# A change to a kernel

A Trainium2 kernel in raw Bass. Each change is traced through the code before it is run; then its result is given, and at the end why.

## The inputs

From the reference program:

~~~python
kernel_name = 'mk_cond_resid_d4_seqx_r2_8cd747'
~~~

The reference program's inputs, by name, type and shape:

~~~text
x: float32 [8, 512, 512]
cond_1024: float32 [8, 512]
mask_Bx1x1xS_ff0: float32 [8, 1, 1, 512]
L0_cond_w_W: float32 [1024, 1024]
L0_cond_w_b: float32 [1024]
L0_cond_wx_W: float32 [512, 512]
L0_cond_wx_b: float32 [512]
L0_cond_wh_W: float32 [512, 512]
L0_cond_wh_b: float32 [512]
L1_cond_Wx: float32 [512, 512]
L1_cond_Wh: float32 [512, 512]
L1_cond_b: float32 [512]
L2_cond_Wx: float32 [512, 512]
L2_cond_Wh: float32 [512, 512]
L2_cond_b: float32 [512]
L3_cond_c_attn_w: float32 [512, 1536]
L3_cond_c_attn_b: float32 [1536]
L3_cond_c_proj_w: float32 [512, 512]
L3_cond_c_proj_b: float32 [512]
L3_cond_uk_w: float32 [512, 512]
L3_cond_uk_b: float32 [512]
L3_cond_uv_w: float32 [512, 512]
L3_cond_uv_b: float32 [512]
~~~

## The kernel

This version passes the check below. Parts that the changes do not touch are left out, as marked.

~~~python
from contextlib import ExitStack
import concourse.bass as bass
from concourse import mybir
F32 = mybir.dt.float32
ALU = mybir.AluOpType
ACT = mybir.ActivationFunctionType
AX = mybir.AxisListType
P = 128
B, T, D = 8, 512, 512
KC = D // P
CH = 16
NCH = T // CH
N = CH * B
ROUNDS = NCH + 4
G0 = 3 * KC
XW = G0 + KC
SLOTS = 2
BIAS_ROWS = [("w_b", 8), ("wh_b", 4), ("wx_b", 4), ("b1", 4), ("b2", 4),
             ("qkv_b", 12), ("proj_b", 4), ("uk_b", 4), ("uv_b", 4)]
BIAS_AT = {}
_at = 0
for _name, _n in BIAS_ROWS:
    BIAS_AT[_name] = _at
    _at += _n
NBIAS = _at
def fills_of(m):
    out = []
    if -1 <= m < NCH - 1:
        out += [(0, g) for g in range(G0)]
    if 0 <= m - 1 < NCH:
        out += [(1, g) for g in range(KC)]
    if 0 <= m - 3 < NCH:
        out += [(2, g) for g in range(KC)]
    return out
def plan(m):
    fills = fills_of(m)
    n = len(fills)
    by_step = [fills[n * s // CH:n * (s + 1) // CH] for s in range(CH)]
    chunk_ops = [[] for _ in range(CH)]
    if m < NCH - 1:
        chunk_ops[0].append(("stage", 0, m + 1))
    at = 1
    for layer, c in ((1, m - 1), (2, m - 3)):
        if 0 <= c < NCH:
            chunk_ops[at].append(("add", layer - 1, c))
            chunk_ops[at + 1].append(("stage", layer, c))
        at += 2
    if 0 <= m - 5 < NCH:
        chunk_ops[at].append(("add", 2, m - 5))
    layers = [l for l, c in ((0, m - 2), (1, m - 4)) if 0 <= c < NCH]
    return {"scan0": 0 <= m < NCH, "scan12": layers, "fills": by_step, "chunk_ops": chunk_ops}
class Mem:
    pass
def clear_signals(nc, mem):
    nc.all_engine_barrier(sems_to_clear=mem.sem_range)
def scan_rounds(nc, mem, sems, first, times):
    plans = [plan(first), plan(first + 1)]
    steps = [(u, t) for u in range(2) for t in range(CH)]
    S = len(steps)
    if times > 1:
        with nc.Fori(0, times) as i:
            scan_block(nc, mem, sems, plans, steps, S, first, i)
            clear_signals(nc, mem)
    else:
        scan_block(nc, mem, sems, plans, steps, S, first, None)
        clear_signals(nc, mem)
def scan_block(nc, mem, sems, plans, steps, S, first, i):
    s = sems
    X, stage, h0, h12, xw0, xw12 = mem.X, mem.stage, mem.h0, mem.h12, mem.xw0, mem.xw12
    def counts(per_step):
        out = [0]
        for u, t in steps:
            out.append(out[-1] + per_step(u, t))
        return out
    n0 = counts(lambda u, t: int(plans[u]["scan0"]))
    n12 = counts(lambda u, t: int(bool(plans[u]["scan12"])))
    nfill = counts(lambda u, t: len(plans[u]["fills"][t]))
    nchunk = counts(lambda u, t: len(plans[u]["chunk_ops"][t]))
    staged = {}
    q = 0
    for u, t in steps:
        for kind, layer, c in plans[u]["chunk_ops"][t]:
            q += 1
            if kind == "stage":
                staged[u, layer] = q
    last_fill = {}
    q = 0
    for u, t in steps:
        for layer, g in plans[u]["fills"][t]:
            q += 1
            last_fill[u, layer] = q
    half = nfill[CH]
    def before(u, t):
        return (u, t - 1) if t else (1 - u, CH - 1)
    with nc.Block(no_gpsimd_drain=True) as block:
        @block.tensor
        def _(pe):
            def main0(n, u, t):
                if n0[n]:
                    pe.wait_ge(s.h0_new, n0[n])
                us, ts = before(u, t)
                for k in range(KC):
                    for j in range(KC):
                        mm = pe.matmul(mem.ps0[32 * j:32 * j + B, 0:G0 // KC * P],
                                       h0[:, us, k, ts, :], mem.wh0[:, k, j, :],
                                       start=(k == 0), stop=(k == KC - 1))
                mm.then_inc(s.main0_done, 1)
            def main12(n, u, t, ks):
                if n12[n] and ks[0] == 0:
                    pe.wait_ge(s.h12_new, n12[n])
                us, ts = before(u, t)
                for k in ks:
                    for l in plans[u]["scan12"]:
                        for j in range(2):
                            at = 32 * (2 * l + j)
                            mm = pe.matmul(mem.ps12[at:at + B, 0:2 * P],
                                           h12[:, us, l, k, ts, :],
                                           mem.wh12[:, l, k, 2 * P * j:2 * P * (j + 1)],
                                           start=(k == 0), stop=(k == KC - 1))
                if ks[-1] == KC - 1:
                    mm.then_inc(s.main12_done, 1)
            fill = 0
            for n, (u, t) in enumerate(steps):
                p = plans[u]
                if p["scan0"]:
                    main0(n, u, t)
                if p["scan12"]:
                    main12(n, u, t, (0, 1))
                if p["scan0"]:
                    pe.wait_ge(s.rows0_copied, n0[n] + 1)
                    for g in range(G0 // KC):
                        mm = pe.transpose(mem.tp0[:, g * P:(g + 1) * P],
                                          mem.rows0[:, g * P:(g + 1) * P], mem.ident[:, :])
                    mm.then_inc(s.turned0, 1)
                if p["scan12"]:
                    main12(n, u, t, (2, 3))
                for layer, g in p["fills"][t]:
                    pe.wait_ge(s.chunk_op, staged[u, layer])
                    if fill >= 2:
                        pe.wait_ge(s.fill_kept, fill - 1)
                    w = mem.wx[layer]
                    for k in range(KC):
                        mm = pe.matmul(mem.fillps[fill % 2][:, 0:N], w[:, k, g * P:(g + 1) * P],
                                       stage[layer][:, k, :], start=(k == 0), stop=(k == KC - 1))
                    mm.then_inc(s.fill_done, 1)
                    fill += 1
                if p["scan12"]:
                    pe.wait_ge(s.rows12_copied, n12[n] + 1)
                    for g in range(2):
                        mm = pe.transpose(mem.tp12[:, g * P:(g + 1) * P],
                                          mem.rows12[:, g * P:(g + 1) * P], mem.ident[:, :])
                    mm.then_inc(s.turned12, 1)
        @block.scalar
        def _(act):
            def tanh12(n, u, t):
                act.wait_ge(s.pre12, n12[n] + 1)
                ls = plans[u]["scan12"]
                l0, l1 = 2 * ls[0], 2 * ls[-1] + 2
                nc.scalar.activation(
                    h12[:, u, :, :, t, :].rearrange("p l (j g) b -> p g (l j) b", g=2)[:, :, l0:l1, :],
                    mem.sum12[:, :, l0:l1, :], ACT.Tanh).then_inc(s.h12_new, 1)
            for n, (u, t) in enumerate(steps):
                p = plans[u]
                if n:
                    v, w = steps[n - 1]
                    if plans[v]["scan12"]:
                        tanh12(n - 1, v, w)
                if n == CH and p["scan12"] and nchunk[CH]:
                    act.wait_ge(s.chunk_op, nchunk[CH])
                if p["scan0"]:
                    act.wait_ge(s.main0_done, n0[n] + 1)
                    nc.scalar.copy(mem.rows0[:, :], mem.ps0[:, 0:G0 // KC * P]).then_inc(s.rows0_copied, 1)
                    act.wait_ge(s.pre0, n0[n] + 1)
                    nc.scalar.activation(mem.gates0[:, :, :], mem.pre0[:, 0:2 * KC, :],
                                         ACT.Sigmoid).then_inc(s.gates0, 1)
                    act.wait_ge(s.memory0, n0[n] + 1)
                    nc.scalar.activation(mem.tanh0[:, :, :], mem.mem0[:, :, :],
                                         ACT.Tanh).then_inc(s.tanh0, 1)
                if p["scan12"]:
                    act.wait_ge(s.main12_done, n12[n] + 1)
                    nc.scalar.copy(mem.rows12[:, :], mem.ps12[:, 0:2 * P]).then_inc(s.rows12_copied, 1)
            u, t = steps[-1]
            if plans[u]["scan12"]:
                tanh12(S - 1, u, t)
        @block.vector
        def _(dve):
            kept = [0]
            def pre12(n, u, t):
                ls = plans[u]["scan12"]
                l0, l1 = 2 * ls[0], 2 * ls[-1] + 2
                dve.wait_ge(s.turned12, n12[n] + 1)
                nc.vector.tensor_tensor(
                    mem.sum12[:, :, l0:l1, :],
                    mem.tp12[:, 0:2 * P].rearrange("p (g j c) -> p g j c", g=2, j=4)[:, :, l0:l1, 0:B],
                    xw12[:, u, :, :, t, :].rearrange("p l (j g) b -> p g (l j) b", g=2)[:, :, l0:l1, :],
                    ALU.add).then_inc(s.pre12, 1)
            def keep_fills(u, t):
                for layer, g in plans[u]["fills"][t]:
                    kept[0] += 1
                    dve.wait_ge(s.fill_done, kept[0])
                    if layer == 0:
                        at = g if g < 2 * KC else g + KC
                        dst = xw0[:, 1 - u, at, :, :]
                        bias = BIAS_AT["w_b"] + g if g < 2 * KC else BIAS_AT["wx_b"] + g - 2 * KC
                    else:
                        dst = xw12[:, 1 - u, layer - 1, g, :, :]
                        bias = BIAS_AT[f"b{layer}"] + g
                    nc.vector.tensor_scalar(
                        dst, mem.fillps[(kept[0] - 1) % 2][:, 0:N].rearrange("p (t b) -> p t b", b=B),
                        mem.biasT[:, bias:bias + 1], None, ALU.add).then_inc(s.fill_kept, 1)
            for n, (u, t) in enumerate(steps):
                p = plans[u]
                if n:
                    v, w = steps[n - 1]
                    if plans[v]["scan12"]:
                        pre12(n - 1, v, w)
                    keep_fills(v, w)
                if n == CH and half:
                    dve.wait_ge(s.fill_kept, half)
                if p["scan0"]:
                    dve.wait_ge(s.turned0, n0[n] + 1)
                    nc.vector.tensor_tensor(
                        mem.pre0[:, :, :],
                        mem.tp0[:, 0:G0 // KC * P].rearrange("p (g c) -> p g c", c=32)[:, :, 0:B],
                        xw0[:, u, 0:G0, t, :], ALU.add).then_inc(s.pre0, 1)
                    dve.wait_ge(s.gates0, n0[n] + 1)
                    nc.vector.tensor_tensor(mem.gated0[:, :, :], mem.gates0[:, 0:KC, :],
                                            mem.pre0[:, 2 * KC:G0, :], ALU.mult).then_inc(s.gated0, 1)
                    dve.wait_ge(s.gated0, n0[n] + 1)
                    nc.vector.tensor_tensor(mem.mem0[:, :, :], mem.gated0[:, :, :],
                                            xw0[:, u, G0:XW, t, :], ALU.add).then_inc(s.memory0, 1)
                    dve.wait_ge(s.tanh0, n0[n] + 1)
                    dve.wait_ge(s.blend0, 2 * n0[n] + 2)
                    nc.vector.tensor_tensor(mem.fresh0[:, :, :], mem.keep0[:, :, :],
                                            mem.tanh0[:, :, :], ALU.mult).then_inc(s.fresh0, 1)
                    dve.wait_ge(s.fresh0, n0[n] + 1)
                    nc.vector.tensor_tensor(h0[:, u, :, t, :], mem.fresh0[:, :, :],
                                            mem.held0[:, :, :], ALU.add).then_inc(s.h0_new, 1)
            u, t = steps[-1]
            if plans[u]["scan12"]:
                pre12(S - 1, u, t)
            keep_fills(u, t)
        @block.gpsimd
        def _(pool):
            def x_chunk(c):
                if i is None:
                    return X[:, :, :, c * CH:(c + 1) * CH]
                return X[:, :, :, bass.ds(i * (2 * CH) + c * CH, CH)]
            done = 0
            for n, (u, t) in enumerate(steps):
                p = plans[u]
                for kind, layer, c in p["chunk_ops"][t]:
                    if kind == "stage":
                        if done:
                            pool.wait_ge(s.chunk_op, done)
                        if u and (0, layer) in last_fill:
                            pool.wait_ge(s.fill_done, last_fill[0, layer])
                        nc.gpsimd.tensor_copy(
                            stage[layer][:, :, :].rearrange("p k (t b) -> p k b t", b=B),
                            x_chunk(c)).then_inc(s.chunk_op, 1)
                    else:
                        if u:
                            if layer == 0:
                                pool.wait_ge(s.h0_new, n0[CH])
                            else:
                                pool.wait_ge(s.h12_new, n12[CH])
                        ring = h0[:, 1 - u, :, :, :] if layer == 0 else h12[:, 1 - u, layer - 1, :, :, :]
                        nc.gpsimd.tensor_tensor(x_chunk(c), x_chunk(c),
                                                ring.rearrange("p k t b -> p k b t"),
                                                ALU.add).then_inc(s.chunk_op, 1)
                    done += 1
                if p["scan0"]:
                    us, ts = before(u, t)
                    if n0[n]:
                        pool.wait_ge(s.h0_new, n0[n])
                    pool.wait_ge(s.gates0, n0[n] + 1)
                    nc.gpsimd.tensor_scalar(mem.keep0[:, :, :], mem.gates0[:, KC:2 * KC, :],
                                            -1.0, 1.0, ALU.mult, ALU.add).then_inc(s.blend0, 1)
                    nc.gpsimd.tensor_tensor(mem.held0[:, :, :], mem.gates0[:, KC:2 * KC, :],
                                            h0[:, us, :, ts, :], ALU.mult).then_inc(s.blend0, 1)
def add_last_chunk(nc, mem):
    with nc.Block(no_gpsimd_drain=True) as block:
        @block.gpsimd
        def _(pool):
            last = mem.X[:, :, :, T - CH:T]
            nc.gpsimd.tensor_tensor(last, last,
                                    mem.h12[:, (NCH - 1) % 2, 1, :, :, :].rearrange("p k t b -> p k b t"), ALU.add)
def setup(nc, mem, sems, a):
    s = sems
    NT = T // P
    tiles = [(b, tc) for b in range(B) for tc in range(NT)]
    loads = []
    for k in range(KC):
        rows = slice(k * P, (k + 1) * P)
        hrows = slice(D + k * P, D + (k + 1) * P)
        for g, src in enumerate((a["w_W"][hrows, 0:D], a["w_W"][hrows, D:2 * D], a["wh_W"][rows, :])):
            loads.append((mem.wh0[:, k, :, g * P:(g + 1) * P], src.rearrange("p (j c) -> p j c", c=P)))
        loads.append((mem.wx[0][:, k, 0:2 * D], a["w_W"][rows, :]))
# ... lines 299 to 304 left out
    XR = 4
    with nc.Block(no_gpsimd_drain=True) as block:
        @block.sync
        def _(sp):
            sp.dma_start(mem.cond_rows[0:B, :], a["cond"]).then_inc(s.small_in, 16)
            for name, n in BIAS_ROWS:
                at = BIAS_AT[name]
                sp.dma_start(mem.bias_rows[at:at + n, :],
                             a[names[name]].rearrange("(r c) -> r c", c=P)).then_inc(s.small_in, 16)
            for q, (b, tc) in enumerate(tiles):
                if q >= XR:
                    sp.wait_ge(s.x_turned, q - XR + 1)
                sp.dma_start(mem.xrows[:, q % XR, :],
                             a["x"][b, tc * P:(tc + 1) * P, :]).then_inc(s.x_in[q % XR], 16)
        @block.scalar
        def _(act):
            for dst, src in loads:
                act.dma_start(dst, src).then_inc(s.weights_in, 16)
            for q, (b, tc) in enumerate(tiles):
                if q % 2:
                    act.wait_ge(s.x_turned, q + 1)
                    nc.scalar.copy(mem.X[:, :, b, tc * P:(tc + 1) * P],
                                   mem.xps[q % 2][:, :].rearrange("p (k t) -> p k t", k=KC)).then_inc(s.x_kept1, 1)
            act.wait_ge(s.weights_in, 16 * len(loads))
        @block.gpsimd
        def _(pool):
            nc.gpsimd.memset(mem.ident[:, :], 0.0).then_inc(s.ident, 1)
            pool.wait_ge(s.ident, 1)
            nc.gpsimd.affine_select(out=mem.ident[:, :], in_=mem.ident[:, :], compare_op=ALU.not_equal,
                                    fill=1.0, base=0, pattern=[[-1, P]],
                                    channel_multiplier=1).then_inc(s.ident, 1)
            nc.gpsimd.memset(mem.xw0[:, :, G0 - KC:G0, :, :], 0.0).then_inc(s.zeroed, 1)
            pool.wait_ge(s.x_kept0, len(tiles) // 2)
            pool.wait_ge(s.x_kept1, len(tiles) // 2)
            nc.gpsimd.tensor_copy(mem.stage[0][:, :, :].rearrange("p k (t b) -> p k b t", b=B),
                                  mem.X[:, :, :, 0:CH]).then_inc(s.chunk_op, 1)
        @block.tensor
        def _(pe):
            pe.wait_ge(s.ident, 2)
            pe.wait_ge(s.small_in, 16 * (1 + len(BIAS_ROWS)))
            for k in range(KC):
                pe.transpose(mem.fillps[0][:, B * k:B * (k + 1)],
                             mem.cond_rows[0:B, k * P:(k + 1) * P], mem.ident[0:B, 0:B])
            pe.transpose(mem.fillps[1][:, 0:NBIAS], mem.bias_rows[0:NBIAS, :],
                         mem.ident[0:NBIAS, 0:NBIAS]).then_inc(s.small_turned, 1)
            for q in range(len(tiles)):
                pe.wait_ge(s.x_in[q % XR], 16 * (q // XR + 1))
                if q >= 2:
                    pe.wait_ge(s.x_kept0 if q % 2 == 0 else s.x_kept1, q // 2)
                for k in range(KC):
                    mm = pe.transpose(mem.xps[q % 2][:, k * P:(k + 1) * P],
                                      mem.xrows[:, q % XR, k * P:(k + 1) * P], mem.ident[:, :])
                mm.then_inc(s.x_turned, 1)
            pe.wait_ge(s.weights_in, 16 * len(loads))
            pe.wait_ge(s.chunk_op, 1)
            pe.wait_ge(s.small_kept, 1)
            for f, (layer, g) in enumerate(fills_of(-1)):
                if f >= 2:
                    pe.wait_ge(s.fill_kept, f - 1)
                for k in range(KC):
                    mm = pe.matmul(mem.fillps[f % 2][:, 0:N], mem.wx[0][:, k, g * P:(g + 1) * P],
                                   mem.stage[0][:, k, :], start=(k == 0), stop=(k == KC - 1))
                mm.then_inc(s.fill_done, 1)
        @block.vector
        def _(dve):
            nc.vector.memset(mem.ps0[:, :], 0.0)
            nc.vector.memset(mem.ps12[:, :], 0.0)
            dve.wait_ge(s.small_turned, 1)
            nc.vector.tensor_copy(mem.biasT[:, :], mem.fillps[1][:, 0:NBIAS]).then_inc(s.bias_kept, 1)
            cond = mem.fillps[0][:, 0:B * KC].rearrange("p (k b) -> p k b", b=B)
            nc.vector.tensor_copy(mem.h0[:, 1, :, CH - 1, :], cond)
            nc.vector.tensor_copy(mem.h12[:, 1, 0, :, CH - 1, :], cond)
            nc.vector.tensor_copy(mem.h12[:, 1, 1, :, CH - 1, :], cond)
            nc.vector.tensor_copy(mem.condT[:, :, :], cond).then_inc(s.small_kept, 1)
            dve.wait_ge(s.bias_kept, 1)
            dve.wait_ge(s.zeroed, 1)
            for slot in range(SLOTS):
                for g in range(KC):
                    at = BIAS_AT["wh_b"] + g
                    addend = mem.xw0[:, slot, G0 - KC + g, :, :]
                    nc.vector.tensor_scalar(addend, addend, mem.biasT[:, at:at + 1], None, ALU.add)
            for q, (b, tc) in enumerate(tiles):
                if q % 2 == 0:
                    dve.wait_ge(s.x_turned, q + 1)
                    nc.vector.tensor_copy(mem.X[:, :, b, tc * P:(tc + 1) * P],
                                          mem.xps[q % 2][:, :].rearrange("p (k t) -> p k t", k=KC)).then_inc(s.x_kept0, 1)
            for f, (layer, g) in enumerate(fills_of(-1)):
                dve.wait_ge(s.fill_done, f + 1)
                at = g if g < 2 * KC else g + KC
                bias = BIAS_AT["w_b"] + g if g < 2 * KC else BIAS_AT["wx_b"] + g - 2 * KC
                nc.vector.tensor_scalar(mem.xw0[:, 0, at, :, :],
                                        mem.fillps[f % 2][:, 0:N].rearrange("p (t b) -> p t b", b=B),
                                        mem.biasT[:, bias:bias + 1], None, ALU.add).then_inc(s.fill_kept, 1)
HG = 4
HPG = 4
HD = P // HPG
QC = T // P
UNITS = HG * QC
RING = 3
LAG = 2
PER_TURN = [4, 2, 1, 1]
TURNS = [HPG // n + 1 for n in PER_TURN]
EXTRAS = 2
FAR = 32
MASK_OUT = -10000.0
FAR_DOWN = -1.0e30
LOWEST = -3.0e38
TRI = [0, P, 3 * P, 6 * P, 10 * P]
def attention_setup(nc, mem, sems, a):
    s = sems
    uk_rows, uv_rows = mem.probsT[:, 0, :, :], mem.probsT[:, 1, :, :]
    ukT, uvT = mem.probsT[:, 2, :, :], mem.probsT[:, 3, :, :]
    turns = [(rows, dst, o, k) for rows, dst in ((uk_rows, ukT), (uv_rows, uvT)) for k in range(KC) for o in range(KC)]
    NTURN = len(turns) // KC
    with nc.Block(no_gpsimd_drain=True) as block:
        @block.sync
        def _(sp):
            sp.dma_start(uk_rows, a["uk_w"].rearrange("(o p) n -> p o n", p=P)).then_inc(s.image_in, 16)
            sp.dma_start(uv_rows, a["uv_w"].rearrange("(o p) n -> p o n", p=P)).then_inc(s.image_in, 16)
            sp.dma_start(mem.row_biases[0:1, 0, :],
                         a["qkv_b"][2 * D:3 * D].rearrange("(o n) -> o n", o=1)).then_inc(s.small_in, 16)
            sp.dma_start(mem.row_biases[0:1, 1, :],
                         a["proj_b"].rearrange("(o n) -> o n", o=1)).then_inc(s.small_in, 16)
            sp.dma_start(mem.w_qkv[:, :, :], a["qkv_w"].rearrange("(k p) n -> p k n", p=P)).then_inc(s.weights_in, 16)
            sp.dma_start(mem.w_proj[:, :, :], a["proj_w"].rearrange("(k p) n -> p k n", p=P)).then_inc(s.weights_in, 16)
            sp.wait_ge(s.weights_in, 32)
        @block.gpsimd
        def _(pool):
            nc.gpsimd.memset(mem.ones[:, :], 1.0).then_inc(s.ident, 1)
            nc.gpsimd.memset(mem.drop_masked[:, :], 0.0).then_inc(s.zeroed, 1)
            nc.gpsimd.memset(mem.drop_kept[:, :], LOWEST).then_inc(s.zeroed, 1)
            pool.wait_ge(s.zeroed, 2)
            nc.gpsimd.affine_select(out=mem.drop_masked[:, :], in_=mem.drop_masked[:, :],
                                    compare_op=ALU.is_ge, fill=FAR_DOWN, base=0,
                                    pattern=[[-1, P]], channel_multiplier=1).then_inc(s.zeroed, 1)
            nc.gpsimd.affine_select(out=mem.drop_kept[:, :], in_=mem.drop_kept[:, :],
                                    compare_op=ALU.is_ge, fill=0.0, base=0,
                                    pattern=[[-1, P]], channel_multiplier=1).then_inc(s.zeroed, 1)
            nc.gpsimd.memset(mem.probs_extra[:, :], 0.0)
            nc.gpsimd.memset(mem.head_wide[:, :], 0.0).then_inc(s.head_wide, 1)
            nc.gpsimd.memset(mem.k_image[:, :, :, :], 0.0).then_inc(s.image_zero, 1)
            nc.gpsimd.memset(mem.v_image[:, :, :, :], 0.0).then_inc(s.image_zero, 1)
        @block.tensor
        def _(pe):
            pe.wait_ge(s.ident, 1)
            pe.wait_ge(s.small_in, 32)
            for q in range(2):
                mm = pe.matmul(mem.banks[q][:, :], mem.ones[0:1, :], mem.row_biases[0:1, q, :],
                               start=True, stop=True)
            mm.then_inc(s.rows_made, 1)
            pe.wait_ge(s.head_wide, 2)
            pe.transpose(mem.banks[6][:, 0:P], mem.head_wide[:, :], mem.ident[:, :]).then_inc(s.head_turned, 1)
            pe.wait_ge(s.image_in, 32)
            for q in range(NTURN):
                if q >= 2:
                    pe.wait_ge(s.turn_kept, q - 1)
                for r in range(KC):
                    rows, dst, o, k = turns[q * KC + r]
                    mm = pe.transpose(mem.banks[2 + q % 2][:, o * P:(o + 1) * P],
                                      rows[:, o, k * P:(k + 1) * P], mem.ident[:, :])
                mm.then_inc(s.turned, 1)
            pe.wait_ge(s.turn_kept, NTURN)
            for q, wT in enumerate((ukT, uvT)):
                for o in range(KC):
                    for k in range(KC):
                        mm = pe.matmul(mem.banks[4 + q][:, B * o:B * (o + 1)],
                                       wT[:, k, o * P:(o + 1) * P], mem.condT[:, k, :],
                                       start=(k == 0), stop=(k == KC - 1))
            mm.then_inc(s.image_made, 1)
        @block.vector
        def _(dve):
            nc.vector.memset(mem.head_rows[:, :], 0.0).then_inc(s.head_zero, 1)
            dve.wait_ge(s.head_zero, 1)
            dve.wait_ge(s.head_wide, 1)
            for g in range(HPG):
                nc.vector.memset(mem.head_rows[HD * g:HD * (g + 1), g:g + 1], 1.0)
                ins = nc.vector.memset(mem.head_wide[HD * g:HD * (g + 1), :].rearrange("p (q c) -> p q c", q=QC)[:, :, EXTRAS * g], 1.0)
            ins.then_inc(s.head_wide, 1)
            nc.vector.memset(mem.tail_sum[:, :], 0.0)
            dve.wait_ge(s.head_turned, 1)
            nc.vector.tensor_copy(mem.head_block[:, :], mem.banks[6][:, 0:P])
            dve.wait_ge(s.rows_made, 1)
            for q in range(2):
                nc.vector.tensor_copy(mem.bias_tiles[:, q, :], mem.banks[q][:, :])
            for q in range(NTURN):
                dve.wait_ge(s.turned, q + 1)
                _, dst, _, k = turns[q * KC]
                nc.vector.tensor_copy(dst[:, k, :], mem.banks[2 + q % 2][:, :]).then_inc(s.turn_kept, 1)
            dve.wait_ge(s.image_made, 1)
            dve.wait_ge(s.image_zero, 2)
            for q, (dst, name) in enumerate(((mem.k_image, "uk_b"), (mem.v_image, "uv_b"))):
                for hg in range(HG):
                    for g in range(HPG):
                        rows = slice(HD * g, HD * (g + 1))
                        col = BIAS_AT[name] + hg
                        nc.vector.tensor_scalar(dst[rows, :, hg, g], mem.banks[4 + q][rows, B * hg:B * (hg + 1)],
                                                mem.biasT[rows, col:col + 1], None, ALU.add)
            at = BIAS_AT["qkv_b"]
            nc.vector.tensor_scalar(mem.q_bias[:, :], mem.biasT[:, at:at + HG], HD ** -0.5, None, ALU.mult)
def attention_pair(nc, mem, sems, a, out, pair):
# ... lines 505 to 520 left out
    PRODUCTS = len(place)
    HEADS = HPG * UNITS
    TURNED = turned_by[-1]
    def batch(u):
        return bass.ds(pair * 2 + u, 1)
    def group_ended(i):
        v = i - LAG
        return units[v][0] if 0 <= v < UNITS and units[v][1] == QC - 1 else None
    with nc.Block(no_gpsimd_drain=True) as block:
        @block.sync
        def _(sp):
            for u in range(2):
                if u:
                    sp.wait_ge(s.rows_made, u)
                sp.dma_start(mem.mask_row[0:1, :], a["mask"][batch(u), :]).then_inc(s.small_in, 16)
            for u in range(2):
                for tc in range(QC):
                    sp.wait_ge(s.out_rows, QC * u + tc + 1)
                    sp.dma_start(out[batch(u), tc * P:(tc + 1) * P, :].rearrange("o t n -> (o t) n"),
                                 mem.out_rows[:, tc % 2, :]).then_inc(s.out_sent[tc % 2], 16)
            sp.wait_ge(s.out_sent[0], 16 * QC)
            sp.wait_ge(s.out_sent[1], 16 * QC)
# ... lines 543 to 575 left out
            def scores(i):
                hg, qc = units[i]
                n = P * (qc + 1)
                pe.wait_ge(s.queries_alone, UNITS * u + i + 1)
                for g in range(HPG):
                    if i:
                        pe.wait_ge(s.scores_read, HEADS * u + HPG * (i - 1) + g + 1)
                    pe.matmul(mem.banks[g][:, 0:n], mem.q_alone[:, i % 2, g, :],
                              mem.kT[:, hg % 2, 0:n], start=True, stop=True).then_inc(s.scores_done, 1)
# ... lines 585 to 673 left out
        @block.scalar
        def _(act):
            def exps(i):
                n = P * (units[i][1] + 1)
                act.wait_ge(s.maxima_ready, UNITS * u + i + 1)
                nc.scalar.activation(mem.probs[:, i % RING, :, 0], mem.neg_max[:, i % RING, :], ACT.Exp,
                                     bias=mem.masked_max[:, 0:1])
                for g in range(HPG):
                    row = mem.probs[:, i % RING, g, 1:EXTRAS + n]
                    nc.scalar.activation(row, row, ACT.Exp, bias=mem.neg_max[:, i % RING, g:g + 1],
                                         accum_out=mem.sums[:, i % RING, g:g + 1]).then_inc(s.exps_done, 1)
            def keep_turn(v):
                hg, qc = units[v]
                if qc == 0 and (u or hg):
                    act.wait_ge(s.weighed, HG * u + hg)
                n, per = qc + 1, PER_TURN[qc]
                for r in range(TURNS[qc]):
                    q = turned_by[v] + r
                    act.wait_ge(s.turned, TURNED * u + q + 1)
                    bank = mem.banks[4 + q % 2]
                    if r < HPG // per:
                        nc.scalar.copy(mem.probsT[:, per * r:per * (r + 1), 0:n, qc * P:(qc + 1) * P],
                                       bank[:, 0:per * n * P].rearrange("p (h k q) -> p h k q", h=per, k=n)).then_inc(s.turn_kept, 1)
                    else:
                        rows = slice(FAR * qc, FAR * qc + EXTRAS * HPG)
                        nc.scalar.copy(mem.probs_extra[rows, qc * P:(qc + 1) * P],
                                       bank[rows, 0:P]).then_inc(s.turn_kept, 1)
            for u in range(2):
                if u:
                    act.wait_ge(s.projecting, 2 * u)
                nc.scalar.copy(mem.xT[:, :, :], mem.X[:, :, batch(u), :].rearrange("p k o t -> p k (o t)")).then_inc(s.x_in_place, 1)
                act.wait_ge(s.masked_ready, u + 1)
                for qc in range(QC - 1):
                    nc.scalar.activation(mem.hidden_rows[:, qc, (qc + 1) * P:T], mem.masked_all[:, (qc + 1) * P:T], ACT.Exp,
                                         bias=mem.neg_masked[:, 0:1], accum_out=mem.tail_sum[:, qc:qc + 1])
                nc.scalar.activation(mem.hidden_col[:, :], mem.masked_col[:, :], ACT.Exp,
                                     bias=mem.neg_masked[:, 0:1]).then_inc(s.hidden_exp, 1)
                for i in range(UNITS + LAG):
                    if 1 <= i <= UNITS:
                        exps(i - 1)
                    if i >= LAG:
                        keep_turn(i - LAG)
        @block.vector
        def _(dve):
# ... lines 718 to 770 left out
            def normalise(i):
# ... lines 772 to 774 left out
                nc.vector.scalar_tensor_tensor(out=mem.sums[:, slot, :], in0=mem.probs[:, slot, :, 0],
                                               scalar=mem.tail_sum[:, qc:qc + 1], in1=mem.sums[:, slot, :],
                                               op0=ALU.mult, op1=ALU.add).then_inc(s.scales, 1)
                dve.wait_ge(s.scales, 2 * UNITS * u + 2 * i + 1)
                nc.vector.reciprocal(mem.scales[:, slot, :], mem.sums[:, slot, :]).then_inc(s.scales, 1)
# ... lines 780 to 789 left out
            for u in range(2):
                dve.wait_ge(s.rows_made, u + 1)
                nc.vector.tensor_scalar(mem.masked_all[:, :], mem.banks[7][:, :], MASK_OUT, None,
                                        ALU.add).then_inc(s.mask_made, 1)
                nc.vector.tensor_copy(mem.mask_all[:, :], mem.banks[7][:, :]).then_inc(s.mask_made, 1)
                nc.vector.tensor_scalar(mem.masked_col[:, :], mem.banks[4][:, 0:QC], MASK_OUT, None, ALU.add)
# ... lines 796 to 800 left out
                for qc in range(QC):
# ... lines 802 to 806 left out
                    ins = nc.vector.tensor_tensor(mem.replacing[:, qc, :], mem.masked_all[:, n:n + P],
                                                  mem.drop_kept[:, :], ALU.add)
                ins.then_inc(s.addends_ready, 1)
                dve.wait_ge(s.addends_ready, u + 1)
# ... lines 811 to 817 left out
                for kc in range(1, QC):
                    dst = mem.hidden_w[:, kc - 1, :].rearrange("p (q g e) -> p q g e", q=QC, e=EXTRAS)[:, 0:kc, 0:HPG, 0]
                    nc.vector.tensor_copy(dst, mem.hidden_col[:, kc:kc + 1].unsqueeze(2).to_broadcast([P, kc, HPG]))
                dve.wait_ge(s.image_kept, u + 1)
                for i in range(UNITS + LAG + 2):
# ... lines 823 to 826 left out
                    if i < UNITS:
                        for job in at_step[i]:
                            keep(u, *job)
                    elif u == 0 and i < UNITS + len(early):
                        keep(1, *early[i - UNITS])
                    hg = group_ended(i - 1) if i else None
                    if hg is not None:
                        dve.wait_ge(s.weighed, HG * u + hg + 1)
                        nc.vector.tensor_copy(mem.attnT[:, hg, :], mem.banks[7][:, :]).then_inc(s.weighed_kept, 1)
                for tc in range(QC):
# ... lines 837 to 839 left out
                    nc.vector.tensor_tensor(mem.out_rows[:, tc % 2, :], mem.banks[tc][:, :],
                                            mem.bias_tiles[:, 1, :], ALU.add).then_inc(s.out_rows, 1)
        @block.gpsimd
        def _(pool):
            def queries_alone(i):
                hg, qc = units[i]
                pool.wait_ge(s.product_kept, PRODUCTS * u + place["q", hg] + 1)
                if i >= 2:
                    pool.wait_ge(s.scores_done, HEADS * u + HPG * (i - 1))
                nc.gpsimd.tensor_tensor(mem.q_alone[:, i % 2, :, :],
                                        mem.qT[:, qc * P:(qc + 1) * P].unsqueeze(1).to_broadcast([P, HPG, P]),
                                        mem.head_rows[:, :].unsqueeze(2).to_broadcast([P, HPG, P]),
                                        ALU.mult).then_inc(s.queries_alone, 1)
            for u in range(2):
                if u:
                    pool.wait_ge(s.product_done, PRODUCTS * u)
                nc.gpsimd.tensor_copy(mem.k_image_b[:, :, :], mem.k_image[:, batch(u), :, :].rearrange("p o h g -> p (o h) g")).then_inc(s.image_b, 1)
                if u:
                    pool.wait_ge(s.projecting, 2 * u)
                nc.gpsimd.memset(mem.widened[:, :, :], 0.0).then_inc(s.wide_zero, 1)
                pool.wait_ge(s.wide_zero, u + 1)
                nc.gpsimd.tensor_copy(
                    mem.v_image_wide[:, :, :].rearrange("p h (q g e) -> p h q g e", q=QC, e=EXTRAS)[:, :, :, 0:HPG, 1],
                    mem.v_image[:, batch(u), :, :].rearrange("p o h g -> p (o h) g").unsqueeze(2).to_broadcast([P, HG, QC, HPG])).then_inc(s.image_b, 1)
                for i in range(UNITS):
                    queries_alone(i)
class Signals:
    def __init__(self, sem):
        self.all = []
        def new(name):
            self.all.append(sem(name))
            return self.all[-1]
        self.small_in = new("small_in")
        self.weights_in = new("weights_in")
# ... lines 874 to 880 left out
        self.x_kept1 = new("x_kept1")
        self.h0_new = new("h0_new")
        self.h12_new = new("h12_new")
        self.main0_done = new("main0_done")
        self.main12_done = new("main12_done")
# ... lines 886 to 888 left out
        self.turned12 = new("turned12")
        self.pre0 = new("pre0")
        self.pre12 = new("pre12")
        self.gates0 = new("gates0")
        self.gated0 = new("gated0")
        self.memory0 = new("memory0")
        self.tanh0 = new("tanh0")
        self.blend0 = new("blend0")
        self.fresh0 = new("fresh0")
        self.fill_done = new("fill_done")
        self.fill_kept = new("fill_kept")
        self.chunk_op = new("chunk_op")
        self.image_in = new("image_in")
        self.rows_made = new("rows_made")
# ... lines 903 to 935 left out
def build(nc, a, out):
    mem = Mem()
    with ExitStack() as ctx:
        def sb(stack, name, shape):
            return stack.enter_context(nc.sbuf_tensor(name, shape, F32))
        def bank(name):
            return ctx.enter_context(nc.psum_tensor(name, [P, 512], F32))
        sems = Signals(lambda name: ctx.enter_context(nc.semaphore(name)))
        nums = [x.num for x in sems.all]
        assert nums == list(range(nums[0], nums[0] + len(nums)))
        mem.sem_range = range(nums[0], nums[-1] + 1)
        banks = [bank(f"bank{q}") for q in range(8)]
        mem.ps0, mem.ps12, mem.tp0, mem.tp12 = banks[0:4]
        mem.fillps = banks[4:6]
        mem.xps = banks[6:8]
        mem.X = sb(ctx, "X", [P, KC, B, T])
        mem.ident = sb(ctx, "ident", [P, P])
        mem.biasT = sb(ctx, "biasT", [P, NBIAS])
        mem.condT = sb(ctx, "condT", [P, KC, B])
        mem.banks = banks
        with ExitStack() as scan:
            mem.h0 = sb(scan, "h0", [P, SLOTS, KC, CH, B])
            mem.h12 = sb(scan, "h12", [P, SLOTS, 2, KC, CH, B])
            mem.wh0 = sb(scan, "wh0", [P, KC, KC, G0 // KC * P])
            mem.wx = [sb(scan, "wx0", [P, KC, 3 * D]), sb(scan, "wx1", [P, KC, D]), sb(scan, "wx2", [P, KC, D])]
            mem.wh12 = sb(scan, "wh12", [P, 2, KC, D])
            mem.xw0 = sb(scan, "xw0", [P, SLOTS, XW, CH, B])
            mem.xw12 = sb(scan, "xw12", [P, SLOTS, 2, KC, CH, B])
            mem.stage = [sb(scan, f"stage{l}", [P, KC, N]) for l in range(3)]
            mem.rows0 = sb(scan, "rows0", [P, G0 // KC * P])
            mem.rows12 = sb(scan, "rows12", [P, 2 * P])
            mem.pre0 = sb(scan, "pre0_sb", [P, G0, B])
            mem.gates0 = sb(scan, "gates0_sb", [P, 2 * KC, B])
            mem.gated0 = sb(scan, "gated0_sb", [P, KC, B])
            mem.mem0 = sb(scan, "mem0", [P, KC, B])
            mem.tanh0 = sb(scan, "tanh0_sb", [P, KC, B])
            mem.keep0 = sb(scan, "keep0", [P, KC, B])
            mem.held0 = sb(scan, "held0", [P, KC, B])
            mem.fresh0 = sb(scan, "fresh0_sb", [P, KC, B])
            mem.sum12 = sb(scan, "sum12", [P, 2, 4, B])
            with ExitStack() as load:
                mem.xrows = sb(load, "xrows", [P, 4, D])
                mem.bias_rows = sb(load, "bias_rows", [P, P])
                mem.cond_rows = sb(load, "cond_rows", [P, D])
                setup(nc, mem, sems, a)
                clear_signals(nc, mem)
            m = 0
            while m < ROUNDS:
                times = (NCH - 2 - m) // 2 if m == 6 else 1
                scan_rounds(nc, mem, sems, m, times)
                m += 2 * times
            add_last_chunk(nc, mem)
            clear_signals(nc, mem)
        mem.w_qkv = sb(ctx, "w_qkv", [P, KC, 3 * D])
        mem.w_proj = sb(ctx, "w_proj", [P, KC, D])
        mem.bias_tiles = sb(ctx, "bias_tiles", [P, 2, D])
        mem.drop_masked = sb(ctx, "drop_masked", [P, P])
        mem.drop_kept = sb(ctx, "drop_kept", [P, P])
        mem.ones = sb(ctx, "ones", [P, P])
        mem.k_image = sb(ctx, "k_image", [P, B, HG, HPG])
        mem.v_image = sb(ctx, "v_image", [P, B, HG, HPG])
        mem.head_rows = sb(ctx, "head_rows", [P, HPG])
        mem.q_bias = sb(ctx, "q_bias", [P, HG])
        mem.probsT = sb(ctx, "probsT", [P, HPG, QC, T])
        mem.xT = sb(ctx, "xT", [P, KC, T])
        mem.row_biases = mem.xT[:, 0:2, :]
        mem.probs_extra = sb(ctx, "probs_extra", [P, T])
        mem.head_block = sb(ctx, "head_block", [P, P])
        mem.tail_sum = sb(ctx, "tail_sum", [P, QC])
        mem.head_wide = mem.xT[:, 2, 0:P]
        mem.q_alone = sb(ctx, "q_alone", [P, 2, HPG, P])
        attention_setup(nc, mem, sems, a)
        clear_signals(nc, mem)
        mem.qT = sb(ctx, "qT", [P, T])
        mem.kT = sb(ctx, "kT", [P, 2, T])
        mem.v = sb(ctx, "v", [P, QC, D])
        mem.attnT = sb(ctx, "attnT", [P, HG, T])
        mem.probs = sb(ctx, "probs", [P, RING, HPG, EXTRAS + T])
        mem.extras = sb(ctx, "extras", [P, RING, HPG * EXTRAS])
        mem.mask_row = sb(ctx, "mask_row", [P, T])
        mem.mask_all = mem.v[:, 0, :]
        mem.widened = mem.attnT[:, 0:2, :]
        mem.v_image_wide = mem.attnT[:, 0, :].rearrange("p (h c) -> p h c", h=HG)
        mem.hidden_w = mem.attnT[:, 1, 0:(QC - 1) * P].rearrange("p (k c) -> p k c", k=QC - 1)
        mem.hidden_rows = mem.probs[:, RING - 1, :, :]
        mem.masked_all = mem.attnT[:, 3, :]
        mem.hidden_v = mem.attnT[:, 3, :]
        mem.masked_col = sb(ctx, "masked_col", [P, QC])
        mem.hidden_col = sb(ctx, "hidden_col", [P, QC])
        mem.neg_masked = sb(ctx, "neg_masked", [P, 1])
        mem.masked_max = sb(ctx, "masked_max", [P, 1])
        mem.addends = sb(ctx, "addends", [P, TRI[-1]])
        mem.replacing = sb(ctx, "replacing", [P, QC, P])
        mem.image_scores = sb(ctx, "image_scores", [P, 2, HPG * QC])
        mem.k_image_b = sb(ctx, "k_image_b", [P, HG, HPG])
        mem.v_extra = sb(ctx, "v_extra", [P, HG, P])
        mem.maxima = sb(ctx, "maxima", [P, RING, HPG])
        mem.top = sb(ctx, "top_sb", [P, HPG])
        mem.neg_max = sb(ctx, "neg_max", [P, RING, HPG])
        mem.sums = sb(ctx, "sums", [P, RING, HPG])
        mem.scales = sb(ctx, "scales_sb", [P, RING, HPG])
        mem.out_rows = mem.probs[:, 0:1, 0:2, 0:T].rearrange("p r g t -> p (r g) t")
# ... lines 1038 to 1040 left out
_INPUTS = {"x": "x", "cond": "cond_1024", "mask": "mask_Bx1x1xS_ff0",
# ... lines 1042 to 1047 left out
def kernel(**inputs):
# ... lines 1049 to 1054 left out
    for short, name in _INPUTS.items():
        v = _np.ascontiguousarray(inputs[name])
        arrays[f"in_{name}_dram"] = v
        args[short] = nc.dram_tensor(f"in_{name}_dram", v.shape, _mybir.dt.from_np(v.dtype), kind="ExternalInput").ap()
    args["mask"] = args["mask"].rearrange("b o1 o2 t -> (b o1 o2) t")
    out = nc.dram_tensor("out_0_dram", (8, 512, 512), _mybir.dt.float32, kind="ExternalOutput").ap()
    build(nc, args, out)
    r = _run(nc, [arrays], core_ids=[0])
    return r.results[0]["out_0_dram"]
~~~

## The check

Each version is built for the chip and then run in the instruction-level simulator with its race detector on. The run must end, and the outputs must be finite and agree with the reference within bounds. A version can fail by a data race, a semaphore race, a deadlock, NaN or inf, wrong values, a read of memory that it has not written, or a refusal by the build. The simulator fills memory that was never written with NaN and refuses most reads of bytes that still belong to an earlier tile.

## Change 1, to the kernel above

~~~diff
--- before.py
+++ after.py
@@ -8,13 +8,15 @@
 P = 128
 B, T, D = 8, 512, 512
 KC = D // P
-CH = 16
+CH = 8
 NCH = T // CH
 N = CH * B
 ROUNDS = NCH + 4
 G0 = 3 * KC
 XW = G0 + KC
 SLOTS = 2
+PER_BLOCK = 4
+RAMP = 8
 BIAS_ROWS = [("w_b", 8), ("wh_b", 4), ("wx_b", 4), ("b1", 4), ("b2", 4),
              ("qkv_b", 12), ("proj_b", 4), ("uk_b", 4), ("uv_b", 4)]
 BIAS_AT = {}
@@ -35,7 +37,8 @@
 def plan(m):
     fills = fills_of(m)
     n = len(fills)
-    by_step = [fills[n * s // CH:n * (s + 1) // CH] for s in range(CH)]
+    late = 0 if m < NCH - 1 else 3
+    by_step = [[]] * late + [fills[n * s // (CH - late):n * (s + 1) // (CH - late)] for s in range(CH - late)]
     chunk_ops = [[] for _ in range(CH)]
     if m < NCH - 1:
         chunk_ops[0].append(("stage", 0, m + 1))
@@ -54,8 +57,8 @@
 def clear_signals(nc, mem):
     nc.all_engine_barrier(sems_to_clear=mem.sem_range)
 def scan_rounds(nc, mem, sems, first, times):
-    plans = [plan(first), plan(first + 1)]
-    steps = [(u, t) for u in range(2) for t in range(CH)]
+    plans = [plan(first + u) for u in range(PER_BLOCK)]
+    steps = [(u, t) for u in range(PER_BLOCK) for t in range(CH)]
     S = len(steps)
     if times > 1:
         with nc.Fori(0, times) as i:
@@ -89,9 +92,8 @@
         for layer, g in plans[u]["fills"][t]:
             q += 1
             last_fill[u, layer] = q
-    half = nfill[CH]
     def before(u, t):
-        return (u, t - 1) if t else (1 - u, CH - 1)
+        return (u % 2, t - 1) if t else (1 - u % 2, CH - 1)
     with nc.Block(no_gpsimd_drain=True) as block:
         @block.tensor
         def _(pe):
@@ -119,7 +121,6 @@
                                            start=(k == 0), stop=(k == KC - 1))
                 if ks[-1] == KC - 1:
                     mm.then_inc(s.main12_done, 1)
-            fill = 0
             for n, (u, t) in enumerate(steps):
                 p = plans[u]
                 if p["scan0"]:
@@ -134,16 +135,15 @@
                     mm.then_inc(s.turned0, 1)
                 if p["scan12"]:
                     main12(n, u, t, (2, 3))
-                for layer, g in p["fills"][t]:
+                if n >= 2 and p["fills"][t] and nfill[n - 1]:
+                    pe.wait_ge(s.fill_kept, nfill[n - 1])
+                for f, (layer, g) in enumerate(p["fills"][t]):
                     pe.wait_ge(s.chunk_op, staged[u, layer])
-                    if fill >= 2:
-                        pe.wait_ge(s.fill_kept, fill - 1)
                     w = mem.wx[layer]
                     for k in range(KC):
-                        mm = pe.matmul(mem.fillps[fill % 2][:, 0:N], w[:, k, g * P:(g + 1) * P],
+                        mm = pe.matmul(mem.fillps[n % 2][:, f * N:(f + 1) * N], w[:, k, g * P:(g + 1) * P],
                                        stage[layer][:, k, :], start=(k == 0), stop=(k == KC - 1))
                     mm.then_inc(s.fill_done, 1)
-                    fill += 1
                 if p["scan12"]:
                     pe.wait_ge(s.rows12_copied, n12[n] + 1)
                     for g in range(2):
@@ -157,7 +157,7 @@
                 ls = plans[u]["scan12"]
                 l0, l1 = 2 * ls[0], 2 * ls[-1] + 2
                 nc.scalar.activation(
-                    h12[:, u, :, :, t, :].rearrange("p l (j g) b -> p g (l j) b", g=2)[:, :, l0:l1, :],
+                    h12[:, u % 2, :, :, t, :].rearrange("p l (j g) b -> p g (l j) b", g=2)[:, :, l0:l1, :],
                     mem.sum12[:, :, l0:l1, :], ACT.Tanh).then_inc(s.h12_new, 1)
             for n, (u, t) in enumerate(steps):
                 p = plans[u]
@@ -165,8 +165,8 @@
                     v, w = steps[n - 1]
                     if plans[v]["scan12"]:
                         tanh12(n - 1, v, w)
-                if n == CH and p["scan12"] and nchunk[CH]:
-                    act.wait_ge(s.chunk_op, nchunk[CH])
+                if n and t == 0 and p["scan12"] and nchunk[n]:
+                    act.wait_ge(s.chunk_op, nchunk[n])
                 if p["scan0"]:
                     act.wait_ge(s.main0_done, n0[n] + 1)
                     nc.scalar.copy(mem.rows0[:, :], mem.ps0[:, 0:G0 // KC * P]).then_inc(s.rows0_copied, 1)
@@ -184,7 +184,6 @@
                 tanh12(S - 1, u, t)
         @block.vector
         def _(dve):
-            kept = [0]
             def pre12(n, u, t):
                 ls = plans[u]["scan12"]
                 l0, l1 = 2 * ls[0], 2 * ls[-1] + 2
@@ -192,21 +191,21 @@
                 nc.vector.tensor_tensor(
                     mem.sum12[:, :, l0:l1, :],
                     mem.tp12[:, 0:2 * P].rearrange("p (g j c) -> p g j c", g=2, j=4)[:, :, l0:l1, 0:B],
-                    xw12[:, u, :, :, t, :].rearrange("p l (j g) b -> p g (l j) b", g=2)[:, :, l0:l1, :],
+                    xw12[:, u % 2, :, :, t, :].rearrange("p l (j g) b -> p g (l j) b", g=2)[:, :, l0:l1, :],
                     ALU.add).then_inc(s.pre12, 1)
-            def keep_fills(u, t):
-                for layer, g in plans[u]["fills"][t]:
-                    kept[0] += 1
-                    dve.wait_ge(s.fill_done, kept[0])
+            def keep_fills(n, u, t):
+                if plans[u]["fills"][t]:
+                    dve.wait_ge(s.fill_done, nfill[n + 1])
+                for f, (layer, g) in enumerate(plans[u]["fills"][t]):
                     if layer == 0:
                         at = g if g < 2 * KC else g + KC
-                        dst = xw0[:, 1 - u, at, :, :]
+                        dst = xw0[:, 1 - u % 2, at, :, :]
                         bias = BIAS_AT["w_b"] + g if g < 2 * KC else BIAS_AT["wx_b"] + g - 2 * KC
                     else:
-                        dst = xw12[:, 1 - u, layer - 1, g, :, :]
+                        dst = xw12[:, 1 - u % 2, layer - 1, g, :, :]
                         bias = BIAS_AT[f"b{layer}"] + g
                     nc.vector.tensor_scalar(
-                        dst, mem.fillps[(kept[0] - 1) % 2][:, 0:N].rearrange("p (t b) -> p t b", b=B),
+                        dst, mem.fillps[n % 2][:, f * N:(f + 1) * N].rearrange("p (t b) -> p t b", b=B),
                         mem.biasT[:, bias:bias + 1], None, ALU.add).then_inc(s.fill_kept, 1)
             for n, (u, t) in enumerate(steps):
                 p = plans[u]
@@ -214,38 +213,38 @@
                     v, w = steps[n - 1]
                     if plans[v]["scan12"]:
                         pre12(n - 1, v, w)
-                    keep_fills(v, w)
-                if n == CH and half:
-                    dve.wait_ge(s.fill_kept, half)
+                    keep_fills(n - 1, v, w)
+                if n and t == 0 and nfill[n]:
+                    dve.wait_ge(s.fill_kept, nfill[n])
                 if p["scan0"]:
                     dve.wait_ge(s.turned0, n0[n] + 1)
                     nc.vector.tensor_tensor(
                         mem.pre0[:, :, :],
                         mem.tp0[:, 0:G0 // KC * P].rearrange("p (g c) -> p g c", c=32)[:, :, 0:B],
-                        xw0[:, u, 0:G0, t, :], ALU.add).then_inc(s.pre0, 1)
+                        xw0[:, u % 2, 0:G0, t, :], ALU.add).then_inc(s.pre0, 1)
                     dve.wait_ge(s.gates0, n0[n] + 1)
                     nc.vector.tensor_tensor(mem.gated0[:, :, :], mem.gates0[:, 0:KC, :],
                                             mem.pre0[:, 2 * KC:G0, :], ALU.mult).then_inc(s.gated0, 1)
                     dve.wait_ge(s.gated0, n0[n] + 1)
                     nc.vector.tensor_tensor(mem.mem0[:, :, :], mem.gated0[:, :, :],
-                                            xw0[:, u, G0:XW, t, :], ALU.add).then_inc(s.memory0, 1)
+                                            xw0[:, u % 2, G0:XW, t, :], ALU.add).then_inc(s.memory0, 1)
                     dve.wait_ge(s.tanh0, n0[n] + 1)
                     dve.wait_ge(s.blend0, 2 * n0[n] + 2)
                     nc.vector.tensor_tensor(mem.fresh0[:, :, :], mem.keep0[:, :, :],
                                             mem.tanh0[:, :, :], ALU.mult).then_inc(s.fresh0, 1)
                     dve.wait_ge(s.fresh0, n0[n] + 1)
-                    nc.vector.tensor_tensor(h0[:, u, :, t, :], mem.fresh0[:, :, :],
+                    nc.vector.tensor_tensor(h0[:, u % 2, :, t, :], mem.fresh0[:, :, :],
                                             mem.held0[:, :, :], ALU.add).then_inc(s.h0_new, 1)
             u, t = steps[-1]
             if plans[u]["scan12"]:
                 pre12(S - 1, u, t)
-            keep_fills(u, t)
+            keep_fills(S - 1, u, t)
         @block.gpsimd
         def _(pool):
             def x_chunk(c):
                 if i is None:
                     return X[:, :, :, c * CH:(c + 1) * CH]
-                return X[:, :, :, bass.ds(i * (2 * CH) + c * CH, CH)]
+                return X[:, :, :, bass.ds(i * (PER_BLOCK * CH) + c * CH, CH)]
             done = 0
             for n, (u, t) in enumerate(steps):
                 p = plans[u]
@@ -253,18 +252,18 @@
                     if kind == "stage":
                         if done:
                             pool.wait_ge(s.chunk_op, done)
-                        if u and (0, layer) in last_fill:
-                            pool.wait_ge(s.fill_done, last_fill[0, layer])
+                        if u and (u - 1, layer) in last_fill:
+                            pool.wait_ge(s.fill_done, last_fill[u - 1, layer])
                         nc.gpsimd.tensor_copy(
                             stage[layer][:, :, :].rearrange("p k (t b) -> p k b t", b=B),
                             x_chunk(c)).then_inc(s.chunk_op, 1)
                     else:
                         if u:
                             if layer == 0:
-                                pool.wait_ge(s.h0_new, n0[CH])
+                                pool.wait_ge(s.h0_new, n0[CH * u])
                             else:
-                                pool.wait_ge(s.h12_new, n12[CH])
-                        ring = h0[:, 1 - u, :, :, :] if layer == 0 else h12[:, 1 - u, layer - 1, :, :, :]
+                                pool.wait_ge(s.h12_new, n12[CH * u])
+                        ring = h0[:, 1 - u % 2, :, :, :] if layer == 0 else h12[:, 1 - u % 2, layer - 1, :, :, :]
                         nc.gpsimd.tensor_tensor(x_chunk(c), x_chunk(c),
                                                 ring.rearrange("p k t b -> p k b t"),
                                                 ALU.add).then_inc(s.chunk_op, 1)
@@ -981,9 +980,9 @@
                 clear_signals(nc, mem)
             m = 0
             while m < ROUNDS:
-                times = (NCH - 2 - m) // 2 if m == 6 else 1
+                times = (NCH - 1 - m) // PER_BLOCK if m == RAMP else 1
                 scan_rounds(nc, mem, sems, m, times)
-                m += 2 * times
+                m += PER_BLOCK * times
             add_last_chunk(nc, mem)
             clear_signals(nc, mem)
         mem.w_qkv = sb(ctx, "w_qkv", [P, KC, 3 * D])
~~~

### Trace

1. The diff in order.
 - Constants: `CH` 16 to 8, so NCH=64, N=64, ROUNDS=68; `PER_BLOCK`=4, `RAMP`=8. Buffers sized by CH and N shrink.
 - `plan`: `late` delays fills by 3 steps for m>=63.
 - `scan_rounds`: four plans and 32 steps per block.
 - `before`: slot by `u % 2`.
 - Tensor fills: bank `fillps[n % 2]`, columns f*N, one `fill_kept` wait per step.
 - Scalar: h12 slot `u % 2`; `chunk_op` wait at each round start.
 - Vector: xw0, xw12 and h0 slots by parity; one `fill_done` wait per step; `fill_kept` wait at each round start.
 - Pool: dynamic stride PER_BLOCK*CH; waits relative to u-1 or CH*u.
 - `build`: loop trip count and advance of m.

2. Block partition. m=0 and 4 run once. At m=8, times=(64-1-8)//4=13, giving rounds 8..59. Then 60 and 64 run once, ending at 68=ROUNDS. The loop reuses plan(8..11). The conditions that vary are m-5>=0 (true from 5) and m<63 (true to 59), so every trip has the same shape. Every block starts on an even m, so u%2 equals m%2.

3. Dynamic index: `bass.ds(i * (PER_BLOCK * CH) + c * CH, CH)`. The largest is i=12, c=12: 384+96=480, chunk 60, which is m+1 for m=59. The smallest is c=3, i=0. Both are inside T=512.

4. Do chunk operations fit in eight steps? Stage0 at 0, add0 at 1, stage1 at 2, add1 at 3, stage2 at 4, add2 at 5. They fit.

5. Can a fill be issued on TensorE before its stage can happen? For full rounds 20 fills have boundaries 0,2,5,7,10,12,15,17,20. Layer 0 covers steps 0-4 with stage at 0; layer 1 begins at step 5 with stage at 2; layer 2 begins at step 6 with stage at 4. For m=1, 16 fills put layer 1 at step 6. At m=63 without a delay layer 1 would be wanted at step 0 while Pool stages at step 2, after gates of steps 0 and 1: a cycle. With `late`=3, eight fills have boundaries 0,1,3,4,6,8 over steps 3-7: layer 1 starts at 3, layer 2 at 6. Round 64 is the same. Rounds 65 and 66 have four layer-2 fills at steps 4-7 with stage at 4, and Pool has no scan0 waits there. Round 67 has none. `[[]] * late` is never mutated and the list length is 8.

6. PSUM fill space: at most three fills in a step, columns 0:192 of 512, within one 2 KiB bank. Does `start=(k == 0)` for f=1 destroy f=0? Group f=0 has finished its four matmuls. The Trainium skill's PSUM page states that first_mm clears the bits of the bank, not the data, and nothing accumulates onto f=0 afterwards. The sums survive.

7. Do TensorE and VectorE meet in a fill bank? At step n TensorE waits `fill_kept` >= `nfill[n - 1]`, all fills of steps 0..n-2. Step 2 in a full round: nfill[1]=2, the fills in bank 4 from step 0. Step 16: nfill[15]=37 covers step 14. Vector waits `fill_done` >= `nfill[n + 1]` before reading, so every matmul of that step has finished, including f=2. While Vector reads bank n%2, TensorE can be only in the other bank. Empty steps (round 64's 0-2) do not break this, since the wait is cumulative. At n=0 and 1 the banks are free after the barrier.

8. Does the per-step wait close a cycle? TensorE at n needs Vector's keep of n-2, made at Vector step n-1 after `pre12(n-2)`, which needs `turned12` of n-2, issued earlier on TensorE. Vector's keep of n-1 needs TensorE fills of n-1, which need a Pool stage at step <= n-1, itself after only the gates of n-2. No cycle.

9. xw slots. Round m fills slot 1-m%2 and reads m%2. At round start Vector runs `pre12` of the last step (old slot), keeps the last fills (the coming slot), then waits `fill_kept` >= nfill[n]; n=8,16,24 give 20,40,60 in a full block. The new pre0 and pre12 reads follow. The next overwrite of the old slot is a keep one step later, after the first new step's `pre12`, whose `turned12` wait follows from h12_new of the preceding step and so from that pre12's completion. For xw0, `memory0` and `tanh0` complete earlier. Bias columns 8..11 are initialised for both slots in setup.

10. Stage buffers. The stage at u waits `last_fill[u - 1, layer]`, a count on `fill_done` incremented by TensorE alone. A missing key means no earlier fill in the previous round; u=0 follows a barrier. Stage waits `chunk_op` >= done, so the preceding add has landed.

11. Ring reads by Pool. add0 at u waits h0_new >= n0[8u], add1 and add2 wait h12_new >= n12[8u]. In block 0, u=3: n12[24]=8, since scan12 starts at u=2. Slot 1-u%2 holds the previous round. Could h12 be overwritten while add2 reads it? Scalar waits nchunk[n] at n=8,16,24, wherever the round has scan12, before that round's tanh; the deferred tanh of n-1 goes to the previous round's slot. h0 has no such wait; is add0 open? The stage1 that follows add0 waits on its `chunk_op` increment, and the later blend0 that Vector waits for is issued behind it. Closed through round 63.

12. Scan12 now starts mid-block, at u=2 of block 0. n12[16]=0, so TensorE skips the h12_new wait; its first reads are `h12` slot 1, column CH-1, layer 0, written in setup before the barrier. Only quadrants 0 and 1 of ps12 are written; the rest hold setup's zero memset, so the 128-row copy and transposes read written data. Layer 1 first runs at m=4, reading slot 1, column CH-1, l=1; round 3 wrote only l=0, because l1=2. Scan0 ends at block boundary 64. Round 66 drops to layer 1 mid-block; `sum12` and h12 slices 2:4 are consistent.

13. Ends. `add_last_chunk` reads slot 63%2=1; layer 2 chunk 63 runs in m=67, u=3, slot 1. Add2 of chunk 62 is in round 67 step 5, the last Pool add of the rounds. X columns 504:512 match. Parts of setup and build are omitted; the printed ones use CH consistently.

14. Semaphores: each counter retains one incrementing engine, and block counts reach 80 fills and 64 blends, cleared after the block. Operands keep their engines and memories; no new name is read before writing. SBUF use falls.

15. Weighing: no fault was found. The riskiest new access is several fills sharing a bank with one wait per step; `pe.wait_ge(s.fill_kept, nfill[n - 1])` together with `dve.wait_ge(s.fill_done, nfill[n + 1])` closes it. The `late` shift removes the round-63 deadlock. The forecast is a pass.

Verdict before the run: it passes the check (chance of passing: 90 in 100).

### Result

The version passed the check.

## Why change 1 passed

A near version deadlocked:

~~~text
DeadlockException: Deadlock detected!
simulate(): machine quiescent with 59 timeline(s) still parked — deadlock:
  core 0 I-10357: parked on SemWait { wait: SyncWait { sync_type: semaphore, id: 119, ant_name: Some("pre12"), wait_mode: sem_ge_imm, wait_value: Some(25), wait_reg: None }, receive_overhead_ns: 8 }
  core 0 I-10841: parked on SemWait { wait: SyncWait { sync_type: semaphore, id: 117, ant_name: Some("turned12"), wait_mode: sem_ge_imm, wait_value: Some(25), wait_reg: None }, receive_overhead_ns: 7 }
[cut]
~~~

From that version to this one:

~~~diff
--- before.py
+++ after.py
@@ -38,5 +38,6 @@
     fills = fills_of(m)
     n = len(fills)
-    by_step = [fills[n * s // CH:n * (s + 1) // CH] for s in range(CH)]
+    late = 0 if m < NCH - 1 else 3
+    by_step = [[]] * late + [fills[n * s // (CH - late):n * (s + 1) // (CH - late)] for s in range(CH - late)]
     chunk_ops = [[] for _ in range(CH)]
     if m < NCH - 1:
~~~

The place that could break is the order of fills against stages in the rounds after the last layer-0 fills. On TensorE the fills wait `pe.wait_ge(s.chunk_op, staged[u, layer])` ahead of that step's `tp12` transposes. Pool reaches `("stage", 1, m - 1)` only at step 2, after the blends of steps 0 and 1.

In round 63, `fills_of` gives eight fills, four for each of layers 1 and 2. The near version puts one in each step, so layer 1 is wanted at step 0, which is n=24 of the block of rounds 60 to 63. TensorE stops there, before `turned12` 25 and `turned0` of step 25. Pool needs the gates of step 25 before it can stage, and they need that `turned0`. The message agrees: waits of 25 are parked on `turned12` and `pre12`, and `n12[24] + 1` is 25. Pool's own wait is in the cut part.

`late = 0 if m < NCH - 1 else 3` moves these fills to steps 3-7, with boundaries 0,1,3,4,6,8. Layer 1 starts at step 3 after its stage at 2, and layer 2 at step 6 after its stage at 4. In full rounds the twelve layer-0 fills already push layer 1 to step 5.

The rule comes from the code: a wait on an in-order queue must not need work queued behind it.

The trace in hindsight. The forecast was right. Step 5 decided it: it named the cycle that round 63 would have without the delay, and the near run shows a deadlock with waits of 25, as that cycle predicts. Its counts hold on recount. 

The pass settles, for the simulator, the single fill waits per step in step 7, the slot reuse in step 9 and the `h0` ring read in step 11. Step 15 called the shared fill banks the riskiest access, while the near run shows the `late` shift to be essential; the step credits that too. Step 13 rests partly on left-out lines of `setup` and `build`. Nothing was run on a chip.

To carry over. When the number of steps in a round shrinks, list for every kind of round, the tail rounds included, the step at which each layer's fill is issued. Compare it with the step at which its stage is queued, and with what that stage's engine must finish first.
